# A change to a kernel

A Trainium2 kernel in raw Bass. Each change is traced through the code before it is run; then its result is given, and at the end why.

## The inputs

From the reference program:

~~~python
kernel_name = 'mk_perceiver_d1_seqx_r8_22f2fb'
~~~

The reference program's inputs, by name, type and shape:

~~~text
x: float32 [4, 128, 128]
ctx_1024: float32 [4, 2048, 128]
mask_Bx1xSxS2_if1: int32 [4, 1, 128, 2048]
L0_xattn_Wq: float32 [128, 128]
L0_xattn_bq: float32 [128]
L0_xattn_Wk: float32 [128, 128]
L0_xattn_bk: float32 [128]
L0_xattn_Wv: float32 [128, 128]
L0_xattn_bv: float32 [128]
L0_xattn_Wo: float32 [128, 128]
L0_xattn_bo: float32 [128]
L0_attn_wq: float32 [128, 128]
L0_attn_bq: float32 [128]
L0_attn_wk: float32 [128, 128]
L0_attn_bk: float32 [128]
L0_attn_wv: float32 [128, 128]
L0_attn_bv: float32 [128]
L0_ffn_W_exp: float32 [128, 512]
L0_ffn_b_exp: float32 [512]
L0_ffn_up_weights: float32 [9, 256, 2, 2]
L0_ffn_up_bias: float32 [512]
L0_ffn_down_weights: float32 [9, 256, 2, 2]
L0_ffn_W_con: float32 [512, 128]
L0_ffn_b_con: float32 [128]
L0_ffn_down_bias: float32 [128]
~~~

## The kernel

This version passes the check below. Parts that the changes do not touch are left out, as marked.

~~~python
from contextlib import ExitStack
import concourse.bass as bass
from concourse import mybir
F32 = mybir.dt.float32
BF16 = mybir.dt.bfloat16
I32 = mybir.dt.int32
ALU = mybir.AluOpType
ACT = mybir.ActivationFunctionType
AX = mybir.AxisListType
EPS = 1e-5
MAX_ROW, MROWS = 0, 3
SLOTS, FOOT = 48, 4
# ... lines 13 to 19 left out
def perceiver_block(nc, x, ctxT_in, mask, w_q, w_k, w_kh, w_v, w_o, a_wqT, a_wkT, a_wvT, w_exp, b_exp, w_low, w_high,
                    w_block, w_row, up_bias, w_conT, bias_cols, bias_rows, out, q_scratch, k_first, k_scratch, q_full, row_scratch,
                    y_scratch):
    B, S, D = x.shape
    KEYS = ctxT_in.shape[2]
    H, DK = 16, 8
    KT = KEYS // 128
    PAIRS = H // 2
    QUADS = H // 4
    G = B * QUADS
    CHUNKS = KEYS // 512
    WAVES = G * CHUNKS
    HID = w_exp.shape[1]
    HB = HID // 128
    LOW, HIGH = w_low.shape[2], w_high.shape[1]
    STAGES = LOW + HIGH
# ... lines 36 to 38 left out
    with ExitStack() as es:
# ... lines 40 to 43 left out
        def sem(name):
            return es.enter_context(nc.semaphore(name))
# ... lines 46 to 53 left out
        qf = sb("qf", [128, B * S])
        qrest = sb("qrest", [128, B * S])
        qparts = sb("qparts", [128, 3, B * S], BF16)
        ident = sb("ident", [128, 128])
        identb = sb("identb", [128, 128], BF16)
        cols = sb("cols", [128, 6])
        abq_s = sb("abq_s", [128, 1])
# ... lines 61 to 64 left out
        aq_sb, ak_sb, av_sb = (sb(n, [128, D]) for n in ("aq_sb", "ak_sb", "av_sb"))
# ... lines 66 to 87 left out
        t_xnT = sb("t_xnT", [128, S])
        s_qT = sb("s_qT", [128, S])
        s_kT = sb("s_kT", [128, S])
        s_v = sb("s_v", [128, D])
# ... lines 92 to 123 left out
        ps_a = psum("ps_a", [128, 4, 512])
        ps_c = psum("ps_c", [128, 3, 512])
        ps_o = psum("ps_o", [128, 512])
        ps_m = ps_a[:, 2, :]
        in_x, in_x1, in_wq, in_wk, in_wkh, in_wv, in_rows, in_tail = map(
            sem, ("in_x", "in_x1", "in_wq", "in_wk", "in_wkh", "in_wv", "in_rows", "in_tail"))
        in_ctx = [[sem(f"in_ctx{i}{c}") for c in range(CHUNKS)] for i in range(2)]
        in_block, in_ffn, in_row, row_out = sem("in_block"), sem("in_ffn"), sem("in_row"), sem("row_out")
        in_up, in_low, in_high, y_saved, y_back = map(sem, ("in_up", "in_low", "in_high", "y_saved", "y_back"))
        q_out = [sem("q_out0"), sem("q_out1")]
        q_in = [sem("q_in0"), sem("q_in1")]
        q_in_first = sem("q_in_first")
        k_out = [sem(f"k_out{c}") for c in range(CHUNKS)]
        k_in_first = [sem(f"k_in_first{c}") for c in range(CHUNKS)]
        k_in = [[sem(f"k_in{i}{z}") for z in range(QUADS)] for i in range(2)]
        k_in_rest = [[sem(f"k_in_rest{i}{z}") for z in range(QUADS)] for i in range(2)]
        zeros_ready = [sem("zeros_ready0"), sem("zeros_ready1")]
        ones_ready, ones_out = sem("ones_ready"), sem("ones_out")
        y_out = sem("y_out")
        dve = sem("dve_chain")
        pool = sem("pool_chain")
# ... lines 145 to 150 stand in the diff
            sem, ("k_ps", "k1_ready", "krest_ready", "k2_ready", "k3_ready", "v_ps", "v_ready", "vt_ones"))
        a_ps, a_max, pv_done = map(sem, ("a_ps", "a_max", "pv_done"))
        b_ps = [sem("b_ps0"), sem("b_ps1")]
        p_ready = [sem("p_ready0"), sem("p_ready1")]
        negmax_ready, mparts_ready, m_ps, m_ready = map(sem, ("negmax_ready", "mparts_ready", "m_ps", "m_ready"))
        oT_ready, o_ps, osum_ready, att_ready = map(sem, ("oT_ready", "o_ps", "osum_ready", "att_ready"))
        tail_ps, tail_sb, t_var, t_rs, x1v_ready, xo_ready, t_xn_ready, s_max_ready = map(
            sem, ("tail_ps", "tail_sb", "t_var", "t_rs", "x1v_ready", "xo_ready", "t_xn_ready", "s_max_ready"))
        up_b_ready, down_ready, out_bias_ready, up_ps, gelu_ready, dn_tps, w_dn_ready, dn_ps, y_ready = map(
            sem, ("up_b_ready", "down_ready", "out_bias_ready", "up_ps", "gelu_ready", "dn_tps", "w_dn_ready", "dn_ps", "y_ready"))
        mask_in = sem("mask_in")
        mask_read, low_ready, low_ps, low_read, flag_ready = map(
            sem, ("mask_read", "low_ready", "low_ps", "low_read", "flag_ready"))
        q_saved, g_in_q, g_in_mask, g_mask_read, g_k_ready, g_qh_ready, g_s_ps, g_max_ready, g_p_ready = map(
            sem, ("q_saved", "g_in_q", "g_in_mask", "g_mask_read", "g_k_ready", "g_qh_ready", "g_s_ps", "g_max_ready", "g_p_ready"))
        g_pT_ps, g_pT_ready, g_o_ps, g_o_read, g_dve = map(
            sem, ("g_pT_ps", "g_pT_ready", "g_o_ps", "g_o_read", "g_dve"))
        def chain_of(eng, s):
            n = [0]
            def link(ins, wait=True):
                n[0] += 1
                ins.then_inc(s, 1)
                if wait:
                    eng.wait_ge(s, n[0])
            return link
        LEAD = 6
        TAIL = ["turn_att", "project", "turn_x1", "qkv", "scores", "turn_p", "self_out", "turn_x2"]
# ... lines 178 to 186 left out
        for what, table in (("k", K_AT), ("v", V_AT)):
# ... lines 188 to 207 left out
        def freed_by(task):
            kind, b, what, c = task
# ... lines 210 to 223 left out
        V_BANK = (ps_a[:, 0, :], ps_a[:, 1, :], ps_o[:], ps_m)
# ... lines 225 to 232 left out
        bank_of, before, last = {}, {}, {}
# ... lines 234 to 240 left out
        give(("prep", 0, "k", 3), 3, -9)
        give(("max", 0, "max", 0), 2, -5)
        before["max", 0, "max", 0] = (qf_ready, 2)
        give(("prep", 1, "v", 3), 0, -3)
        give(("prep", 1, "k", 0), 1, -2)
# ... lines 246 to 252 left out
        for task in [("out", G - 1, "out", 0)] + [("tail", B - 1, what, 0) for what in TAIL]:
            give(task, 2, at)
        G_PREP = [("k", c) for c in range(CHUNKS)] + [("v", c) for c in range(CHUNKS)]
        general = [t for b in range(B, 2 * B) for t in [("prep", b) + p for p in G_PREP] + [("tail", b, what, 0) for what in TAIL]]
        before[general[0]] = (y_ready, B)
        for task, earlier in zip(general[1:], general):
            before[task] = freed_by(earlier)
        def k_loaded(b, z):
            return k_in[b % 2][z], 32 * (b // 2 + b % 2) + (64 if b % 2 == 0 and z > 0 else 0)
        def k_bias(b):
            return cols[:, 1:2] if b == 0 else cols[:, 5:6]
# ... lines 264 to 272 stand in the diff
        PIECES = [("blocks", 0)] + [("stage", n) for n in range(STAGES)] + [("row", 0)] + [("stage", n) for n in range(STAGES, 2 * STAGES)]
        QUOTA = ((0, 0, 0), (0, 0, 1), (0, 0, 1), (0, 0, 2), (0, 0, 2), (0, 0, 1), (0, 0, 1), (0, 0, 1), (0, 0, 1), (0, 0, 2), (0, 0, 1), (0, 0, 2), (0, 0, 2), (0, 0, 2), (0, 0, 1), (0, 0, 0))
        pieces_of, at_piece = [], 0
        for quotas in QUOTA:
            pieces_of.append([])
# ... lines 278 to 289 left out
        def put_k_first(eng, c, slot):
            eng.wait_ge(*((k3_ready, c + 1) if slot == 0 else (k1_ready, c + 1)))
            sl = slice(512 * c, 512 * c + 512)
            src = kparts[:, 0:2, sl] if slot == 0 else kparts[:, 2:3, sl].broadcast_to([128, 2, 512])
            eng.dma_start(k_first[8 * slot:8 * slot + 16, :, sl].rearrange("(i d) h k -> (d h) i k", i=2), src).then_inc(k_out[c], 16)
        def get_k_first(eng, z, c0, c1, done, heads=(0, 1)):
            eng.wait_ge(ones_ready, z + 1)
            for c in range(c0, c1):
                eng.wait_ge(k_out[c], 32)
            for row, n, r in FIRST_LOADS:
                for h in heads:
                    src = k_first[r:r + n, :, 512 * c0:512 * c1].rearrange("r (z e h) k -> r z e h k", z=QUADS, e=2)
                    at = SLOT_ROW[h] + row
                    eng.dma_start(kstack[at:at + n, 0, 2 * z:2 * z + 2, 512 * c0:512 * c1], src[:, z, :, h, :]).then_inc(done, 16)
# ... lines 304 to 322 left out
        def get_k(eng, b, z):
            for half in range(2):
                get_half(eng, b, z, half)
        def put_q(eng, i, s0, n):
# ... lines 327 to 329 left out
            eng.wait_ge(q_split, 3 * i + part + 1)
            eng.dma_start(q_scratch[DK * s0:DK * (s0 + n), :, sl].rearrange("(s d) h c -> (d h) s c", s=n),
                          qparts[:, part:part + 1, sl].broadcast_to([128, n, S * (b1 - b0)])).then_inc(q_out[i], 16)
        def get_q(eng, i, heads, p0, p1, done):
            b0, b1 = PHASES[i]
            sl = slice(S * b0, S * b1)
            eng.wait_ge(zeros_ready[i], 1)
            eng.wait_ge(q_out[i], 48)
            for h in heads:
                src = q_scratch[:, 2 * p0:2 * p1, sl].rearrange("r (p h) c -> r p h c", h=2)
                eng.dma_start(qstack[SLOT_ROW[h]:SLOT_ROW[h] + SLOTS, p0:p1, sl], src[:, :, h, :]).then_inc(done, 16)
        @block.sync
        def _(sp):
            def load_ctx(b, c):
                if b >= 2:
                    sp.wait_ge(v_ps, CHUNKS * (b - 2) + c + 1)
                    sp.wait_ge(k_ps, CHUNKS * (b - 2) + c + 1)
                sl = slice(512 * c, 512 * c + 512)
                sp.dma_start(ctxT[:, b % 2, sl], ctxT_in[b % B, :, sl]).then_inc(in_ctx[b % 2][c], 16)
# ... lines 349 to 354 stand in the diff
            sp.dma_start(wq_sb[:], w_q).then_inc(in_wq, 16)
            for c in range(1, CHUNKS):
                load_ctx(0, c)
            sp.dma_start(wv_sb[:], w_v).then_inc(in_wv, 16)
# ... lines 359 to 362 left out
            get_k_first(sp, 0, 0, 1, k_in_first[0], (0,))
            put_k_first(sp, 1, 0)
            get_q(sp, 0, (0,), 0, 2, q_in_first)
            for c in range(2, CHUNKS):
                put_k_first(sp, c, 0)
            for c in range(1, CHUNKS):
                get_k_first(sp, 0, c, c + 1, k_in_first[c], (0,))
            get_q(sp, 0, (0,), 2, PAIRS, q_in[0])
            for c in range(2):
                load_ctx(1, c)
            get_k_first(sp, 1, 0, CHUNKS, k_in[0][1], (0,))
# ... lines 374 to 376 left out
            get_k_first(sp, 2, 0, CHUNKS, k_in[0][2])
# ... lines 378 to 392 left out
            sp.dma_start(q_full, qf[:]).then_inc(q_saved, 16)
# ... lines 394 to 396 left out
            get_k(sp, 1, 1)
            sp.dma_start(up_y[:, 0, :], w_exp).then_inc(in_up, 16)
            put_chunk(2, 0)
# ... lines 400 to 402 left out
            for dst, src in ((wo_sb, w_o), (aq_sb, a_wqT), (ak_sb, a_wkT), (av_sb, a_wvT)):
                sp.dma_start(dst[:], src).then_inc(in_tail, 16)
            get_k(sp, 1, 2)
            for c in range(2, CHUNKS):
                load_ctx(3, c)
            put_chunk(2, 1)
            for b in range(2, B):
                put_ones(sp, b)
            get_k(sp, 1, 3)
            put_chunk(2, 2)
            sp.dma_start(down_y[:, STAGES % 2, :], w_conT).then_inc(in_ffn, 16)
            sp.dma_start(row_w[:], w_row).then_inc(in_ffn, 16)
            sp.dma_start(ub_col[:], up_bias).then_inc(in_ffn, 16)
            sp.wait_ge(row_out, 16)
# ... lines 417 to 430 stand in the diff
                sp.dma_start(mask_sb[:, m, :], mask[m, 0]).then_inc(mask_in, 16)
            def store(turn):
                for b in range(B):
                    sp.wait_ge(y_ready, B * turn + b + 1)
# ... lines 435 to 449 left out
        def _(gp):
            link = chain_of(gp, pool)
            link(nc.gpsimd.memset(ident[:], 0.0))
# ... lines 453 to 464 left out
            def split_third(b, c):
# ... lines 466 to 468 left out
                nc.gpsimd.tensor_tensor(kparts[:, 0, sl], krest[:, c % 2, :], kparts[:, 1, sl],
                                        ALU.subtract).then_inc(k3_ready, 1)
            def split_max(g):
# ... lines 472 to 481 left out
                nc.gpsimd.tensor_tensor(part[:, :, :, MAX_ROW + 2], mrest[:, i, :, :], part[:, :, :, MAX_ROW + 1],
                                        ALU.subtract).then_inc(mparts_ready, 1)
# ... lines 484 to 489 left out
            def load_low(turn):
                size = LOW * HID // 2
                gp.dma_start(stage_w[:].rearrange("p a w -> p (a w)")[:, 0:size],
                             w_low[turn].rearrange("q s w -> q (s w)").unsqueeze(0).broadcast_to([D // HB, HB, size])).then_inc(in_low, 16)
            def load_high(turn):
                gp.dma_start(stage_w[:].rearrange("p s w -> p (s w)"), w_high[turn].rearrange("s w -> (s w)").partition_broadcast(128)).then_inc(in_high, 16)
            def butterfly(s, y, turn, weights):
# ... lines 497 to 503 left out
                link(nc.gpsimd.tensor_tensor(va, weights[:, :, :, 0, :], first, ALU.mult), wait=False)
                link(nc.gpsimd.tensor_tensor(vb, weights[:, :, :, 1, :], second, ALU.mult))
                link(nc.gpsimd.tensor_tensor(y[:, (turn + 1) % 2, :], a, b, ALU.add))
            def stage(n):
                up = n < STAGES
# ... lines 509 to 522 left out
                link(nc.gpsimd.tensor_tensor(va, w0, first, ALU.mult), wait=False)
                link(nc.gpsimd.tensor_tensor(vb, w1, second, ALU.mult))
                nc.gpsimd.tensor_tensor(y[:, (n + 1) % 2, :], bf_a[:], bf_b[:], ALU.add).then_inc(stage_done, 1)
            def save_y(n):
                up = n == LOW
                y = (up_y if up else down_y)[:, n % 2, :]
                gp.wait_ge(stage_done, n)
                if up:
                    gp.dma_start(y_scratch[0].rearrange("q (r e) l -> r q (e l)", e=HB), y).then_inc(y_saved, 16)
                    load_high(0)
                else:
                    gp.dma_start(y_scratch[1].rearrange("q d l -> d q l"), y.rearrange("p (q l) -> p q l", q=HB)).then_inc(y_saved, 16)
                    load_low(1)
            def take_y(n):
                up = n == LOW
                y = (up_y if up else down_y)[:, n % 2, :]
                gp.wait_ge(y_saved, 16 if up else 32)
                if up:
                    gp.dma_start(y.rearrange("p (q l) -> p q l", q=HB), y_scratch[0].rearrange("q d l -> d q l")).then_inc(y_back, 16)
                else:
                    gp.dma_start(y, y_scratch[1].rearrange("q (r e) l -> r q (e l)", e=HB)).then_inc(y_back, 16)
# ... lines 544 to 587 left out
            def split_q(i):
                sl = slice(S * PHASES[i][0], S * PHASES[i][1])
                gp.wait_ge(qf_ready, i + 1)
                nc.gpsimd.tensor_copy(qparts[:, 0, sl], qf[:, sl]).then_inc(q_split, 1)
                gp.wait_ge(q_split, 3 * i + 1)
                link(nc.gpsimd.tensor_tensor(qrest[:, sl], qf[:, sl], qparts[:, 0, sl], ALU.subtract))
                nc.gpsimd.tensor_copy(qparts[:, 1, sl], qrest[:, sl]).then_inc(q_split, 1)
                gp.wait_ge(q_split, 3 * i + 2)
                nc.gpsimd.tensor_tensor(qparts[:, 2, sl], qrest[:, sl], qparts[:, 1, sl], ALU.subtract).then_inc(q_split, 1)
# ... lines 597 to 621 left out
            for g in range(G):
# ... lines 623 to 647 left out
                if g == 2:
# ... lines 649 to 651 left out
                    nc.gpsimd.tensor_tensor(xo_sb[:], x_sb[:], rows[:, 0:1, :].broadcast_to([128, B, D]), ALU.add).then_inc(xo_ready, 1)
# ... lines 653 to 662 left out
        def _(act_e):
            link = chain_of(act_e, act)
            def take(task, src):
                kind, b, what, c = task
                n = CHUNKS * b + c
                sl = slice(512 * c, 512 * c + 512)
                if what == "max":
                    act_e.wait_ge(m_ps, b + 1)
                    g_b, z = divmod(b, QUADS)
                    for h in range(2):
                        at = 64 * h + MAX_ROW
                        nc.scalar.copy(qstack[at:at + MROWS, 2 * z:2 * z + 2, S * g_b:S * g_b + S],
                                       src[at:at + MROWS, 0:128].bitcast(BF16).rearrange("m (e s) -> m e s", e=2)).then_inc(m_ready, 1)
                elif what == "k" and b >= B:
                    act_e.wait_ge(k_ps, n + 1)
                    nc.scalar.activation(g_kT[:, sl], src, ACT.Identity, bias=cols[:, 1:2]).then_inc(g_k_ready, 1)
                elif what == "v" and b >= B:
                    act_e.wait_ge(v_ps, n + 1)
                    nc.scalar.copy(g_v[:, sl], src).then_inc(v_ready, 1)
                elif what == "k":
                    act_e.wait_ge(k_ps, n + 1)
                    if b == 0:
                        act_e.wait_ge(in_wk, 32)
                    else:
                        act_e.wait_ge(k_out[c], 32 + 96 * (b - 1))
                    nc.scalar.activation(kparts[:, 2, sl], src, ACT.Identity, bias=k_bias(b)).then_inc(k1_ready, 1)
                elif what == "v":
                    act_e.wait_ge(v_ps, n + 1)
                    if b >= VT:
                        act_e.wait_ge(pv_done, CHUNKS * QUADS * (b - VT + 1))
                    nc.scalar.copy(vt[:, b % VT, 4 * c:4 * c + 4, :, 0:DK],
                                   src.rearrange("p (t h d) -> p t h d", t=4, h=H)).then_inc(v_ready, 1)
                elif kind == "tail":
                    if what in ("project", "self_out"):
                        return
                    act_e.wait_ge(tail_ps, len(TAIL) * b + TAIL.index(what) + 1)
                    if what == "turn_att":
# ... lines 700 to 705 stand in the diff
                        nc.scalar.copy(s_v[:], src[:, 2 * S:2 * S + D]).then_inc(tail_sb, 1)
                    elif what == "scores":
                        act_e.wait_ge(s_max_ready, b + 1)
                        nc.scalar.activation(s_p[:], src[:, 0:S], ACT.Exp, bias=s_negmax[:],
                                             accum_out=s_sum[:]).then_inc(tail_sb, 1)
                    elif what == "turn_p":
                        nc.scalar.copy(s_pT[:], src[:, 0:S]).then_inc(tail_sb, 1)
                    elif what == "turn_x2":
                        nc.scalar.copy(f_xnT[:, S * (b % B):S * (b % B) + S], src[:, 0:S]).then_inc(tail_sb, 1)
            def exp_half(n, e, h):
                act_e.wait_ge(b_ps[h], 2 * n + e + 1)
                if n >= PROBS and (e, h) == (0, 1):
                    act_e.wait_ge(pv_done, n - PROBS + 1)
                nc.scalar.activation(probs[:, n % PROBS, e, h, :], ring(("key", n, e, h)), ACT.Exp).then_inc(p_ready[h], 1)
            def take_outputs(g):
                act_e.wait_ge(pv_done, CHUNKS * (g + 1))
                if g >= 2:
                    act_e.wait_ge(o_ps, g - 1)
                nc.scalar.copy(oT[:, g % 2, :], ps_o[:, 0:S]).then_inc(oT_ready, 1)
            def take_xn(i):
                b0, b1 = PHASES[i]
                act_e.wait_ge(xnT_ps, i + 1)
                nc.scalar.copy(xnT[:, S * b0:S * b1], ps_o[:, S * b0:S * b1]).then_inc(xnT_ready, 1)
            act_e.dma_start(wk_sb[:], w_k).then_inc(in_wk, 16)
            act_e.dma_start(cols[:], bias_cols).then_inc(in_wk, 16)
            act_e.wait_ge(consts, 2)
            nc.scalar.activation(table_row[:], neg_half[:, 0:1], ACT.Exp)
# ... lines 733 to 753 stand in the diff
            take(("prep", 1, "v", 3), V1_BANK[3])
            take(("prep", 1, "k", 0), K1_BANK)
            for n in range(WAVES):
                g, c = divmod(n, CHUNKS)
                if (c, 0) == OUT_AT and g >= 1:
                    take_outputs(g - 1)
                ended = tasks_at(n - 1, 1) if n else []
                for task in ended:
                    if task[2] != "scores":
                        take(task, ring(task))
                exp_half(n, 0, 1)
                exp_half(n, 0, 0)
                for task in ended:
                    if task[2] == "scores":
                        take(task, ring(task))
                for task in tasks_at(n, 0):
                    if task[0] != "out":
                        take(task, ring(task))
                if (c, 1) == OUT_AT and g >= 1:
                    take_outputs(g - 1)
                exp_half(n, 1, 1)
                exp_half(n, 1, 0)
            def tail(b):
                for what in TAIL:
                    take(("tail", b, what, 0), ps_m)
            def load_table(function):
                nc.scalar.activation(table_row[:], neg_half[:, 0:1], function)
            def hidden(turn, i, j0, j1):
                b0, b1 = FFN_PHASES[i]
                sl = slice(S * b0, S * b1)
                act_e.wait_ge(up_b_ready, 1)
                for j in range(j0, j1):
                    act_e.wait_ge(up_ps, HB * (2 * turn + i) + j + 1)
# ... lines 787 to 803 stand in the diff
                for b in range(B):
                    for what, c in G_PREP:
                        take(("prep", B + b, what, c), ps_m)
                    with act_e.Fori(0, H) as h:
                        n = h + H * b + 1
                        act_e.wait_ge(g_max_ready, n)
                        nc.scalar.activation(g_s, g_s, ACT.Exp, bias=g_negmax, accum_out=g_sum).then_inc(g_p_ready, 1)
                        act_e.wait_ge(g_pT_ps, n)
                        for c in range(CHUNKS):
                            ins = nc.scalar.copy(g_pT[:, 512 * c:512 * c + 512], g_bank(c))
                        ins.then_inc(g_pT_ready, 1)
                    if b < B - 1:
                        tail(B + b)
                last_tail(1)
        @block.vector
        def _(ve):
            link = chain_of(ve, dve)
            def split_rest(b, c, src):
# ... lines 822 to 826 left out
                nc.vector.scalar_tensor_tensor(out=krest[:, c % 2, :], in0=src, scalar=k_bias(b),
                                               in1=kparts[:, 2, sl], op0=ALU.add, op1=ALU.subtract).then_inc(krest_ready, 1)
# ... lines 829 to 843 left out
            def take_sums(g):
                ve.wait_ge(o_ps, g + 1)
                b, z = divmod(g, QUADS)
                src = ring(("out", g, "out", 0))[:, 0:128].rearrange("q (j d) -> q j d", j=4)[:, :, 0:DK + 1]
                nc.vector.tensor_copy(osum[:, b % 2, 4 * z:4 * z + 4, :], src).then_inc(osum_ready, 1)
            def normalise(b):
                if b < B:
                    ve.wait_ge(osum_ready, QUADS * (b + 1))
                if b >= 1:
                    ve.wait_ge(tail_ps, len(TAIL) * (b - 1) + 1)
                i = b % 2
                link(nc.vector.reciprocal(rsum[:, i, :], osum[:, i, :, DK]))
                nc.vector.tensor_tensor(att[:].rearrange("q (h d) -> q h d", h=H), osum[:, i, :, 0:DK],
                                        rsum[:, i, :].unsqueeze(2).broadcast_to([128, H, DK]),
                                        ALU.mult).then_inc(att_ready, 1)
            def take(task, src):
                kind, b, what, c = task
# ... lines 861 to 866 stand in the diff
                    ve.wait_ge(tail_sb, len(TAIL) * b + TAIL.index("scores") + 1)
                    link(nc.vector.reciprocal(s_rsum[:], s_sum[:]))
                    ve.wait_ge(x1v_ready, b + 1)
                ve.wait_ge(tail_ps, len(TAIL) * b + TAIL.index(what) + 1)
                if what == "project":
                    if b == 0:
                        ve.wait_ge(xo_ready, 1)
                    if b >= 1:
                        ve.wait_ge(x1v_ready, b)
                    nc.vector.tensor_tensor(x1[:], src[:, 0:D], xo_sb[:, b % B, :], ALU.add).then_inc(tail_sb, 1)
                    ve.wait_ge(tail_sb, len(TAIL) * b + TAIL.index(what) + 1)
                    tail_stats(x1[:])
                elif what == "scores":
                    nc.vector.tensor_reduce(s_negmax[:], src[:, 0:S], AX.X, ALU.max, negate=True).then_inc(s_max_ready, 1)
                elif what == "self_out":
                    nc.vector.scalar_tensor_tensor(out=x2[:, b % B, :], in0=src[:, 0:D], scalar=s_rsum[:], in1=x1v[:],
                                                   op0=ALU.mult, op1=ALU.add).then_inc(tail_sb, 1)
                    ve.wait_ge(tail_sb, len(TAIL) * b + TAIL.index(what) + 1)
                    tail_stats(x2[:, b % B, :])
            def tail_stats(src):
                link(nc.vector.bn_stats(t_stats[:], src))
                link(nc.vector.bn_aggr(t_mom[:], t_stats[:]))
                nc.vector.tensor_scalar_add(t_mom[:, 1:2], t_mom[:, 1:2], EPS).then_inc(t_var, 1)
            def tail_norm(b, second):
                ve.wait_ge(t_rs, 2 * b + second + 1)
                nc.vector.tensor_scalar(t_xn[:], x2[:, b % B, :] if second else x1[:], t_mom[:, 0:1], t_rstd[:],
                                        ALU.subtract, ALU.mult).then_inc(t_xn_ready, 1)
# ... lines 894 to 904 left out
                nc.vector.tensor_scalar(flag[:], flag_f[:], 0.0, None, ALU.is_equal).then_inc(flag_ready, 1)
            def take_q(i):
                sl = slice(S * PHASES[i][0], S * PHASES[i][1])
                ve.wait_ge(q_ps, i + 1)
# ... lines 909 to 919 stand in the diff
                b0, b1 = PHASES[i]
                ve.wait_ge((in_x, in_x1)[i], 16)
                for b in range(b0, b1):
                    link(nc.vector.bn_stats(stats[:, b, :], x_sb[:, b, :]), wait=(b == b1 - 1))
                for b in range(b0, b1):
                    link(nc.vector.bn_aggr(moments[:, b, :], stats[:, b, :]), wait=(b == b1 - 1))
                nc.vector.tensor_scalar_add(moments[:, b0:b1, 1], moments[:, b0:b1, 1], EPS).then_inc(var_ready, 1)
            def norm_x(i):
                b0, b1 = PHASES[i]
                ve.wait_ge(rstd_ready, i + 1)
                for b in range(b0, b1):
                    nc.vector.tensor_scalar(xn[:, b, :], x_sb[:, b, :], moments[:, b, 0:1], rstd[:, b:b + 1],
                                            ALU.subtract, ALU.mult).then_inc(xn_ready, 1)
# ... lines 933 to 954 left out
            for n in range(WAVES):
# ... lines 956 to 980 left out
                for task in tasks_at(n, 1):
                    if task[0] == "tail":
                        take(task, ring(task))
                    elif task[0] == "ffn":
                        ve.wait_ge(dn_tps, 1)
                        nc.vector.tensor_copy(xnT[:].rearrange("l (q r e) -> l e r q", q=HB, e=HB), ring(task).rearrange("l (e r q) -> l e r q", q=HB, e=HB)).then_inc(w_dn_ready, 1)
# ... lines 987 to 990 left out
            def tail(b):
# ... lines 992 to 998 left out
            def result(turn, b):
                ve.wait_ge(dn_ps, B * turn + b + 1)
                nc.vector.tensor_tensor(y_sb[:, b, :], DOWN_BANK[b][:, 0:D], x2b[:, b, :], ALU.add).then_inc(y_ready, 1)
# ... lines 1002 to 1051 left out
        def _(pe):
            def put(task, dst, piece=0, pieces=1):
                kind, b, what, c = task
                n = CHUNKS * b + c
                last = piece == pieces - 1
                if what == "out":
                    pe.wait_ge(oT_ready, b + 1)
                    nc.tensor.transpose(dst[:, 0:128], oT[:, b % 2, :], ident[:]).then_inc(o_ps, 1)
# ... lines 1060 to 1069 left out
                elif what == "k":
# ... lines 1071 to 1078 left out
                    ins = nc.tensor.matmul(dst[:, at], weights[:], ctxT[:, b % 2, 512 * c:512 * c + 512][:, at], start=True, stop=True)
                    if last:
                        ins.then_inc(k_ps, 1)
                elif what == "v":
                    pe.wait_ge(in_ctx[b % 2][c], 16 * (b // 2 + 1))
                    pe.wait_ge(in_wv, 16)
                    for t in range(4 // pieces * piece, 4 // pieces * (piece + 1)):
                        key = 512 * c + 128 * t
                        ins = nc.tensor.matmul(dst[:, 128 * t:128 * t + 128], ctxT[:, b % 2, key:key + 128], wv_sb[:],
# ... lines 1088 to 1090 left out
                elif what == "turn_att":
                    pe.wait_ge(att_ready, b + 1)
                    nc.tensor.transpose(dst[:, 0:S], att[:], ident[:]).then_inc(tail_ps, 1)
                elif what == "project":
                    pe.wait_ge(in_tail, 64)
                    nc.tensor.matmul(dst[:, 0:D], attT[:], wo_sb[:], start=True, stop=True).then_inc(tail_ps, 1)
                elif what in ("turn_x1", "turn_x2"):
                    pe.wait_ge(t_xn_ready, 2 * b + 1 + (what == "turn_x2"))
# ... lines 1099 to 1105 stand in the diff
                elif what == "turn_p":
                    nc.tensor.transpose(dst[:, 0:S], s_p[:], ident[:]).then_inc(tail_ps, 1)
                elif what == "self_out":
                    nc.tensor.matmul(dst[:, 0:D], s_pT[:], s_v[:], start=True, stop=True).then_inc(tail_ps, 1)
# ... lines 1110 to 1116 stand in the diff
                g, c = divmod(m, CHUNKS)
                b, z = divmod(g, QUADS)
                p = 2 * z + e
                if (e, h) == (0, 0):
                    if g == 0:
                        if c == 0:
                            pe.wait_ge(ones_ready, 1)
                            pe.wait_ge(q_in_first, 32)
                        pe.wait_ge(k_in_first[c], 64)
                    elif c == 0:
                        if g == 1:
                            pe.wait_ge(q_in[0], 32)
                        if b < 2:
                            pe.wait_ge(ones_ready, QUADS * b + z + 1)
# ... lines 1131 to 1141 left out
            def by_key(n, e, h):
# ... lines 1143 to 1148 left out
                dst = ring(("key", n, e, h))
# ... lines 1150 to 1154 left out
                ins.then_inc(b_ps[h], 1)
            def pair_by_key(n, e):
# ... lines 1157 to 1162 left out
                for t in range(4):
                    key = 512 * c + 128 * t
                    for h in (1, 0):
# ... lines 1166 to 1168 left out
                        if t == 3:
                            ins.then_inc(b_ps[h], 1)
# ... lines 1171 to 1200 left out
            def keep_clock(n, dst):
                for i in range(n):
                    nc.tensor.transpose(dst.bitcast(BF16), identb[:], identb[:])
            pe.wait_ge(consts, 1)
            keep_clock(WARM, ps_a[:, 0, 0:64])
            put(("prep", 0, "k", 0), K_BANK[0])
# ... lines 1207 to 1209 left out
            for c in range(1, CHUNKS):
                put(("prep", 0, "k", c), K_BANK[c])
            pe.wait_ge(xnT_ready, 1)
            for c in range(3):
                put(("prep", 0, "v", c), V_BANK[c])
            pe.wait_ge(qf_ready, 1)
            put(("prep", 0, "v", 3), V_BANK[3])
            pe.wait_ge(v_ready, 1)
            keep_clock(FILL, ps_a[:, 0, 0:64])
            pe.wait_ge(krest_ready, CHUNKS)
            for m in range(LEAD):
                for e in range(2):
                    for h in range(2):
                        by_query(m, e, h)
                    if (m, e) == (0, 1):
                        pe.wait_ge(v_ready, 3)
                        turn_xn(1)
# ... lines 1227 to 1232 stand in the diff
                        pe.wait_ge(v_ready, 2)
                        put(("prep", 1, "v", 1), V1_BANK[1])
                    elif (m, e) == (4, 0):
                        pe.wait_ge(xnT_ready, 2)
                        put(("prep", 1, "v", 2), V1_BANK[2])
                    elif (m, e) == (4, 1):
                        put_shared(("max", 0, "max", 0))
                    elif (m, e) == (5, 0):
                        pe.wait_ge(v_ready, CHUNKS + 1)
                        put(("prep", 1, "v", 3), V1_BANK[3])
                    elif (m, e) == (5, 1):
                        pe.wait_ge(v_ready, CHUNKS + 2)
                        put(("prep", 1, "k", 0), K1_BANK)
                    else:
                        keep_clock(HOLD, ps_a[:, 3, 0:64])
# ... lines 1248 to 1270 left out
            def tail(b):
                for what in TAIL:
                    put_shared(("tail", b, what, 0))
            def up(turn, i, j):
                b0, b1 = FFN_PHASES[i]
                pe.wait_ge(tail_sb, len(TAIL) * (B * turn + b1))
                if (turn, i) == (0, 0):
                    pe.wait_ge(a_max, 4 * WAVES)
                nc.tensor.matmul(UP_BANK[j][:, S * b0:S * b1], up_y[:, STAGES % 2, 128 * j:128 * j + 128],
                                 f_xnT[:, S * b0:S * b1], start=True, stop=True).then_inc(up_ps, 1)
            def down(turn, b):
# ... lines 1282 to 1284 left out
                if (turn, b) == (0, 2):
                    pe.wait_ge(low_read, 1)
                for j in range(HB):
                    pe.wait_ge(gelu_ready, HB * (2 * turn + i) + j + 1)
                    ins = nc.tensor.matmul(DOWN_BANK[b][:, 0:D], f_h[:, j, S * b:S * b + S], w_dn[:, j, :],
# ... lines 1290 to 1299 stand in the diff
                        up(turn, 0, 2)
                    elif what == "project":
                        up(turn, 0, 3)
                    elif what == "turn_x1":
# ... lines 1304 to 1306 left out
                    elif what == "scores":
# ... lines 1308 to 1311 left out
                    if turn == 0 and what in ("project", "qkv"):
                        keep_clock(KEEP, ps_c[:, 0, 0:64])
                for j in range(HB):
                    up(turn, 1, j)
                pe.wait_ge(tail_sb, len(TAIL) * (B * turn + B))
# ... lines 1317 to 1344 left out
def kernel(**inputs):
# ... lines 1346 to 1391 left out
    q_scratch = nc.dram_tensor("q_scratch", (48, heads, shape[0] * shape[1]), BF16).ap()
    k_first = nc.dram_tensor("k_first", (32, heads, keys), BF16).ap()
# ... lines 1394 to 1400 left out
~~~

## The check

Each version is built for the chip and then run in the instruction-level simulator with its race detector on. The run must end, and the outputs must be finite and agree with the reference within bounds. A version can fail by a data race, a semaphore race, a deadlock, NaN or inf, wrong values, a read of memory that it has not written, or a refusal by the build. The simulator fills memory that was never written with NaN and refuses most reads of bytes that still belong to an earlier tile.

## Change 1, to the kernel above

~~~diff
--- before.py
+++ after.py
@@ -145,6 +145,8 @@
         act = sem("act_chain")
         stage_done = sem("stage_done")
         consts = sem("consts")
+        s_qk_ready = sem("s_qk_ready")
+        q_rest_ready = sem("q_rest_ready")
         var_ready, rstd_ready, xn_ready, xnT_ps, xnT_ready, q_ps, qf_ready, q_split = map(
             sem, ("var_ready", "rstd_ready", "xn_ready", "xnT_ps", "xnT_ready", "q_ps", "qf_ready", "q_split"))
         k_ps, k1_ready, krest_ready, k2_ready, k3_ready, v_ps, v_ready, vt_ones = map(
@@ -264,9 +266,10 @@
         def ring(task):
             return ps_a[:, bank_of[task], :]
         PHASES = ((0, 1), (1, B))
-        WARM, FILL, HOLD, KEEP = 24, 70, 6, 12
+        WARM, FILL, HOLD, KEEP = 24, 28, 6, 12
         UP_BANK = (ps_c[:, 0, :], ps_c[:, 1, :], ps_c[:, 2, :], ps_a[:, 3, :])
         DOWN_BANK = (ps_a[:, 0, :], ps_a[:, 1, :], ps_o[:], ps_m)
+        LAST_K_BANK = ps_a[:, 1, :]
         FFN_PHASES = ((0, B - 1), (B - 1, B))
         def g_bank(c):
             return K_BANK[c]
@@ -349,6 +352,9 @@
             def put_chunk(b, c):
                 for part in range(3):
                     put_k(sp, b, c, part)
+            def after_keys(n):
+                for h in range(2):
+                    sp.wait_ge(b_ps[h], 2 * n)
             sp.dma_start(x_sb[:, 0, :], x[0]).then_inc(in_x, 16)
             load_ctx(0, 0)
             sp.dma_start(x_sb[:, 1:B, :], x[1:B].rearrange("b s d -> s b d")).then_inc(in_x1, 16)
@@ -417,14 +423,16 @@
             sp.dma_start(row_y[:, 0, :], row_scratch.rearrange("o (p c) -> c (o p)", c=BLOCK),
                          allow_slow_non_contiguous=True).then_inc(in_row, 16)
             put_chunk(2, 3)
-            for b in range(2, B):
-                for h in range(2):
-                    sp.wait_ge(b_ps[h], 2 * CHUNKS * QUADS * (b - 1))
-                for z in range(QUADS):
-                    get_k(sp, b, z)
-                if b + 1 < B:
-                    for c in range(CHUNKS):
-                        put_chunk(b + 1, c)
+            for z in range(QUADS):
+                after_keys(CHUNKS * QUADS + 1 + 2 * z)
+                get_k(sp, 2, z)
+                if z >= 2:
+                    put_chunk(3, z - 2)
+            for c in range(2, CHUNKS):
+                put_chunk(3, c)
+            for z in range(QUADS):
+                after_keys(2 * CHUNKS * QUADS + 4 + 3 * z)
+                get_k(sp, 3, z)
             for h in range(2):
                 sp.wait_ge(b_ps[h], 2 * CHUNKS * QUADS * (B - 1))
             for m in range(B):
@@ -700,6 +708,9 @@
                         nc.scalar.activation(attT[:], src[:, 0:S], ACT.Identity, bias=cols[:, 2:3]).then_inc(tail_sb, 1)
                     elif what == "turn_x1":
                         nc.scalar.copy(t_xnT[:], src[:, 0:S]).then_inc(tail_sb, 1)
+                    elif what == "qkv" and b % B == B - 1:
+                        nc.scalar.activation(s_qT[:], src[:, 0:S], ACT.Identity, bias=abq_s[:], scale=float(D) ** -0.5).then_inc(s_qk_ready, 1)
+                        nc.scalar.copy(s_v[:], src[:, 2 * S:2 * S + D]).then_inc(tail_sb, 1)
                     elif what == "qkv":
                         link(nc.scalar.activation(s_qT[:], src[:, 0:S], ACT.Identity, bias=abq_s[:], scale=float(D) ** -0.5), wait=False)
                         link(nc.scalar.activation(s_kT[:], src[:, S:2 * S], ACT.Identity, bias=cols[:, 4:5]), wait=False)
@@ -733,21 +744,26 @@
             take(("prep", 0, "k", 0), K_BANK[0])
             take_xn(0)
             put_k_first(act_e, 0, 2)
+            act_e.wait_ge(qf_ready, 1)
+            nc.scalar.copy(qparts[:, 0, 0:S], qf[:, 0:S]).then_inc(q_split, 1)
+            act_e.wait_ge(q_rest_ready, 1)
+            nc.scalar.copy(qparts[:, 1, 0:S], qrest[:, 0:S]).then_inc(q_split, 1)
             for c in range(1, CHUNKS):
                 take(("prep", 0, "k", c), K_BANK[c])
                 put_k_first(act_e, c, 2)
+                if c == CHUNKS - 2:
+                    get_k_first(act_e, 0, 0, 1, k_in_first[0], (1,))
+            get_q(act_e, 0, (1,), 0, 2, q_in_first)
             link(nc.scalar.mul(abq_s[:], cols[:, 3:4], float(D) ** -0.5))
             act_e.wait_ge(vt_ones, 1)
-            take(("prep", 0, "v", 0), V_BANK[0])
-            get_k_first(act_e, 0, 0, 1, k_in_first[0], (1,))
-            get_q(act_e, 0, (1,), 0, 2, q_in_first)
-            for c in range(1, CHUNKS):
+            for c in range(CHUNKS):
                 take(("prep", 0, "v", c), V_BANK[c])
-            for c in range(1, CHUNKS):
+            for c in range(1, CHUNKS - 1):
                 get_k_first(act_e, 0, c, c + 1, k_in_first[c], (1,))
+            take_xn(1)
+            get_k_first(act_e, 0, CHUNKS - 1, CHUNKS, k_in_first[CHUNKS - 1], (1,))
             get_q(act_e, 0, (1,), 2, PAIRS, q_in[0])
             get_k_first(act_e, 1, 0, CHUNKS, k_in[0][1], (1,))
-            take_xn(1)
             for c in range(3):
                 take(("prep", 1, "v", c), V1_BANK[c])
             take(("max", 0, "max", 0), ps_m)
@@ -787,17 +803,16 @@
                     nc.scalar.activation(f_h[:, j, sl], UP_BANK[j][:, sl], ACT.Gelu,
                                          bias=up_bcol[:, j:j + 1]).then_inc(gelu_ready, 1)
             def last_tail(turn):
-                hidden(turn, 0, 0, 1)
                 for what in TAIL:
                     take(("tail", B * turn + B - 1, what, 0), ps_m)
                     if what == "turn_att":
-                        hidden(turn, 0, 1, HB)
+                        hidden(turn, 0, 0, HB)
                         load_table(ACT.Exp)
                     elif what == "turn_p":
                         load_table(ACT.Gelu)
                 hidden(turn, 1, 0, HB)
+            take_outputs(G - 1)
             load_table(ACT.Gelu)
-            take_outputs(G - 1)
             last_tail(0)
             with masked(act_e):
                 act_e.wait_ge(y_out, 16 * B)
@@ -861,6 +876,10 @@
                 if what == "k" and b < B:
                     split_rest(b, c, src)
                     return
+                if kind == "tail" and what == "qkv" and b % B == B - 1:
+                    ve.wait_ge(tail_ps, len(TAIL) * b + TAIL.index(what) + 1)
+                    nc.vector.tensor_scalar_add(s_kT[:], LAST_K_BANK[:, 0:S], cols[:, 4:5]).then_inc(s_qk_ready, 1)
+                    return
                 if kind != "tail" or what not in ("project", "scores", "self_out"):
                     return
                 if what == "self_out":
@@ -909,11 +928,8 @@
                 nc.vector.tensor_scalar(qf[:, sl], ps_m[:, sl], cols[:, 0:1], float(DK) ** -0.5, ALU.add, ALU.mult).then_inc(qf_ready, 1)
             def split_q(i):
                 sl = slice(S * PHASES[i][0], S * PHASES[i][1])
-                ve.wait_ge(qf_ready, i + 1)
-                nc.vector.tensor_copy(qparts[:, 0, sl], qf[:, sl]).then_inc(q_split, 1)
                 ve.wait_ge(q_split, 3 * i + 1)
-                link(nc.vector.tensor_tensor(qrest[:, sl], qf[:, sl], qparts[:, 0, sl], ALU.subtract))
-                nc.vector.tensor_copy(qparts[:, 1, sl], qrest[:, sl]).then_inc(q_split, 1)
+                nc.vector.tensor_tensor(qrest[:, sl], qf[:, sl], qparts[:, 0, sl], ALU.subtract).then_inc(q_rest_ready, 1)
                 ve.wait_ge(q_split, 3 * i + 2)
                 nc.vector.tensor_tensor(qparts[:, 2, sl], qrest[:, sl], qparts[:, 1, sl], ALU.subtract).then_inc(q_split, 1)
             def stats_x(i):
@@ -1099,7 +1115,8 @@
                     nc.tensor.transpose(dst[:, 0:S], t_xn[:], ident[:]).then_inc(tail_ps, 1)
                 elif what == "qkv":
                     nc.tensor.matmul(dst[:, 0:S], aq_sb[:], t_xnT[:], start=True, stop=True)
-                    nc.tensor.matmul(dst[:, S:2 * S], ak_sb[:], t_xnT[:], start=True, stop=True)
+                    k_dst = LAST_K_BANK[:, 0:S] if b % B == B - 1 else dst[:, S:2 * S]
+                    nc.tensor.matmul(k_dst, ak_sb[:], t_xnT[:], start=True, stop=True)
                     nc.tensor.matmul(dst[:, 2 * S:2 * S + D], t_xnT[:], av_sb[:], start=True, stop=True).then_inc(tail_ps, 1)
                 elif what == "scores":
                     nc.tensor.matmul(dst[:, 0:S], s_qT[:], s_kT[:], start=True, stop=True).then_inc(tail_ps, 1)
@@ -1110,7 +1127,9 @@
             def put_shared(task, dst=ps_m, piece=0, pieces=1):
                 if piece == 0:
                     pe.wait_ge(*before[task])
-                if task[0] == "tail" and task[2] != TAIL[0]:
+                if task[2] == "scores" and task[1] % B == B - 1:
+                    pe.wait_ge(s_qk_ready, 2 * (task[1] // B + 1))
+                elif task[0] == "tail" and task[2] != TAIL[0]:
                     pe.wait_ge(tail_sb, len(TAIL) * task[1] + TAIL.index(task[2]))
                 put(task, dst, piece, pieces)
             def by_query(m, e, h):
@@ -1227,6 +1246,7 @@
                     elif (m, e) == (1, 1):
                         pe.wait_ge(v_ready, 4)
                         project_q(1)
+                        keep_clock(HOLD, ps_a[:, 3, 0:64])
                     elif (m, e) == (2, 1):
                         put(("prep", 1, "v", 0), V1_BANK[0])
                     elif (m, e) == (3, 0):
@@ -1290,10 +1310,10 @@
                                            start=(j == 0), stop=(j == HB - 1))
                 ins.then_inc(dn_ps, 1)
             def last_tail(turn):
-                up(turn, 0, 0)
                 if turn == 0:
                     put_shared(("out", G - 1, "out", 0))
-                up(turn, 0, 1)
+                for j in range(2):
+                    up(turn, 0, j)
                 for what in TAIL:
                     put_shared(("tail", B * turn + B - 1, what, 0))
                     if what == "turn_att":
~~~

### Trace

1. Hunks in order.
   - Two new semaphores, `s_qk_ready` and `q_rest_ready`.
   - `FILL` goes from 70 to 28, and `LAST_K_BANK` names ps_a bank 1.
   - SP: `after_keys`, and new waits and order for `get_k` of b=2 and b=3 and `put_chunk(3, ...)` (kstack, k_scratch, b_ps).
   - Act: the last tail's qkv writes s_qT and s_v only. In the prologue Act makes q parts 0 and 1, and the k/q loads and `take_xn(1)` move.
   - Act `last_tail`: `hidden` j=0 and `take_outputs` move.
   - Vector: s_kT comes from `LAST_K_BANK`; `split_q` keeps the two subtractions.
   - PE: `k_dst`, a new scores wait, an extra `keep_clock` at (1,1), and out before up.

2. Semaphore total. The printed list sums to about 130 plus two, against 256 in the Trainium skill's overview. Closed.

3. q split. Act waits qf_ready 1, copies part 0 over 0:S, q_split=1. Vector waits q_split 1, writes qrest, q_rest_ready=1. Act waits for it and writes part 1, q_split=2. Vector waits 2 and writes part 2, q_split=3. Vector dropped its own qf_ready wait and its link. Does it still see its qrest write as complete? Act's second copy waits q_rest_ready, and q_split 2 follows it, so the wait at 2 covers both. PHASES[0] is (0,1), so the column ranges match. Phase 1 has its own `split_q` on GpSimd, whose first increment waits qf_ready 2; Vector produces that in `take_q(1)`. The call order is in left-out lines, but nothing in the diff alters it.

4. Can Act's early qf_ready wait deadlock? Act has already done `take(("prep", 0, "k", 0))` and `take_xn(0)`, so k1_ready=1 and xnT_ready=1. PE fills K_BANK 1 to 3 without waiting on Act's reads of them. qf_ready 1 needs PE's projection and Vector's `take_q(0)`. A stall arises only if Vector runs `split_rest(0, 1)` before `take_q(0)`; those lines (933 to 954) are left out and remain a residual risk.

5. Moved loads. `get_k_first(..., 0, 0, 1, ..., (1,))` now follows c=2. It needs ones_ready 1 and k_out[0]=32, from Act's slot 2 put and SP's slot 0 put gated by k3_ready 1, a chunk 0 value. `get_q` needs q_out[0]=48, from parts 0 to 2, with no dependence on v_ready. PE waits k_in_first[0] at 64 and q_in_first at 32; SP and Act still each give their half.

6. `take_xn(1)` now precedes the chunk 3 load. It needs xnT_ps 2, which PE issues at (m,e)=(0,1) after v_ready 3. PE has then needed only k_in_first[0] and q_in_first, both issued. Chunk 3 is first needed at m=3. All four v takes precede it, so v_ready 3 arrives. No cycle.

7. Extra `keep_clock` at (1,1) writes ps_a[:, 3, 0:64]. The else branch writes the same columns at (1,0) and (2,0). PE issued nothing else there in the printed code between them, and krest_ready 4 was waited before the loop. V1 puts start at (2,1). Closed.

8. SP keys. CHUNKS=4, QUADS=4, 16 waves per batch, two b_ps increments per head per wave. For b=2 the waits are at 17, 19, 21, 23 waves; slot 0's b=0 readers end at wave 15. With LEAD=6, b=2 quad z is first queried at m=32+4z, during wave 26+4z: 26, 30, 34, 38. Each wait is met before that. For b=3 the waits are 36, 39, 42, 45 against first queries at waves 42, 46, 50, 54, and b=1's readers of slot 1 end at wave 31. No cycle from these.

9. `put_chunk(3, 0)` is now issued before `get_k(sp, 2, 3)`. Can it overwrite k_scratch rows of b=2? The printed order already has `put_chunk(2, 0)` before `get_k(sp, 1, 2)`, so adjacent batches must have separate scratch regions. If regions go by parity, b=1's reads were queued earlier and the new put comes later than before. `put_chunk(3, 0)` must complete its k waits before wave 38; all of b=3's keys are needed by wave 42, and the prep slots are in left-out lines.

10. Last qkv. PE writes q and v to ps_m and k to ps_a bank 1. Earlier key scores in bank 1 were read by Act's exps; PE's wait tail_sb 27 comes from later work on Act's queue, so these reads are done. Vector reads bank 1 after tail_ps 28 and writes s_kT; Act writes s_qT. Scores wait s_qk_ready 2 (turn 0) or 4 (turn 1), one from each engine per turn. PE reading s_kT of the batch before is finished, since tail_ps 28 follows it. PSUM source and per-partition scalar are legal on Vector.

11. The scores matmul writes ps_m[:, 0:S] while Act may still read ps_m[:, 2S:2S+D] into s_v, since s_qk_ready precedes that copy. The Trainium skill's PSUM page makes same bank and quadrant on two engines a collision even on disjoint columns. The tail_sb wait was replaced. However `put_shared` still runs `pe.wait_ge(*before[task])` first. The last tail's tasks are given to bank 2 in order. The general ones use `freed_by(earlier)` explicitly, and `give` keeps `before` and `last` per bank. The preceding task is qkv, whose release after Act's copy is tail_sb 28 (60 in turn 1). The bodies are left out, but a release wait of this form covers the copy.

12. Bank 1 is also DOWN_BANK[1]. A `down(turn, 1)` placed after scores follows s_qk_ready, so Vector's read has ended. One placed in the unseen turn_x1 branch would clash; lines 1304 to 1306 are left out. Vector's qkv call relies on its tail calling `take` for every TAIL entry, which the filter on `what` suggests.

13. Last tail order. PE does out, up 0, up 1, turn_att; Act does take_outputs, turn_att, then hidden 0 to 3. Up 3 follows project, which needs tail_sb 25, given before hidden. UP banks are distinct for each j. The Gelu and Exp loads still precede their uses.

14. The riskiest new access is the scores write into ps_m beside Act's s_v read, which the remaining `before[task]` wait closes. Bank 1 against the down matmuls comes next. No certain fault appears; the forecast is a pass, with doubt left by unseen orders.

Verdict before the run: it passes the check (chance of passing: 76 in 100).

### Result

The version failed with a data race.

~~~text
PsumBankConflict: PSUM bank conflict (core 0): PE WRITE(ps_c) and the earlier Activation READ(ps_c) both use PSUM bank 4, partitions 0-31, and nothing orders them: the earlier instruction is Activation instruction #387 and engine PE is only synchronized with Activation instructions through #386.
Prior Instruction I-1787 : ACT Activation wait:S[up_ps]>=1 out=[dt.float32@probs_set:[[4096, 128], [1, 384]]] in=[dt.float32@ps_c_set:[[1536, 128], [1, 384]], dt.float32@up_bcol_set:[[4, 128], [1, 1]], 1, 0] func=ActivationFunctionType.Gelu  update:S[gelu_ready]++1
Current Instruction I-6988 :  PE Matmult out=[dt.bfloat16@ps_c_set:[[3072, 128], [1, 128]]] in=[dt.bfloat16@identb_set:[[128, 128], [1, 128]], dt.bfloat16@identb_set:[[128, 128], [1, 128]]] start_tensor_calc=True stop_tensor_calc=True is_transpose=True tile_size=(128, 128) tile_position=(0, 0) 
~~~

## Trying a fix

The message pairs Act's Gelu (instruction I-1787, Activation #387, wait up_ps >= 1) reading ps_c bank 4 with a PE bf16 identity transpose (I-6988) writing it. The Gelu is `hidden` with j=0 in turn 0 on `UP_BANK[0]`, that is `ps_c[:, 0, :]`; the transpose is `keep_clock(KEEP, ps_c[:, 0, 0:64])`. After `project`, PE has only waited tail_sb 25, given by Act's turn_att activation, #386. Formerly `hidden(turn, 0, 0, 1)` stood before turn_att, so that wait covered it. The change's `hidden(turn, 0, 0, HB)` puts all four Gelus after turn_att. PE needs the first gelu_ready increment before `keep_clock`. Waiting there keeps Act's new order. The `keep_clock` after qkv already follows tail_sb 27, which Act gives after all four Gelus.

~~~diff
--- before.py
+++ after.py
@@ -1331,4 +1331,5 @@
                             down(turn, b)
                     if turn == 0 and what in ("project", "qkv"):
+                        pe.wait_ge(gelu_ready, 1)
                         keep_clock(KEEP, ps_c[:, 0, 0:64])
                 for j in range(HB):
~~~

gelu_ready 1 is attached to the Gelu that reads bank 4, so the transposes follow it; later increments come from the same engine in order. No cycle appears: that Gelu needs up_ps 1, turn_att and up_b_ready, and Act formerly waited up_b_ready even before turn_att. Up 3 is issued ahead of the new wait. What remains is a hidden second fault, such as bank 1 against the down matmuls or the scores write beside the s_v read. A pass is likely. Chance of passing: 87 in 100.

The patched version passed the check.

The run confirms that `pe.wait_ge(gelu_ready, 1)` orders the transposes after the j=0 read and adds no deadlock; it does not test the chip, where the patched version was not run. The patch cures the fault and keeps the order Act got from the change. The transposes can no longer run before the first Gelu ends, and that freedom was the fault. Before the call after "qkv" the same wait is already met. The check asks for no other mending, but the order of the scores write after the `s_v` read, and of the down matmuls on bank 1, rests on left-out lines.

## Why change 1 failed

An increment on a ScalarE compute instruction vouches for that instruction, for the compute the engine ran before it (not for DMAs it issued) and for what the engine had waited for, but for nothing behind it in the queue, which is strict FIFO. With `hidden(turn, 0, 0, 1)` ahead of the TAIL loop, the "turn_att" increment covered the j=0 read without a wait of its own.

The Trainium skill's PSUM page makes a TensorE write and a ScalarE read in one bank and quadrant at the same time a hardware error, and the transposes could overwrite columns 0 to 63 before Gelu reads them. A chip could report that error or return wrong values; the failing version was not run on one.

The trace in hindsight. Step 13 went wrong. It states the decisive fact, "needs tail_sb 25, given before hidden", but uses it only to rule out a deadlock. It then says "UP banks are distinct for each j" and never lists the other writer of `UP_BANK[0]`, the unchanged clock-keeping call under `if turn == 0 and what in ("project", "qkv"):`. Step 7 checked only the newly added `keep_clock` call.

Step 14 inherits the error: "No certain fault appears" is false, and neither of the two places it ranked riskiest is the one reported. Step 11 closed the `s_v` read by inferring a release value from `freed_by`, whose body is left out and whose use is printed only for the general tasks; neither the failing version nor the patched version drew a report on that pair. Step 9 ends without a finding.

The count of `tail_sb` 25, 27 and 28 and of `tail_ps` 28 holds.

To carry over. When a PSUM access moves past an instruction whose semaphore increment used to cover it, list every later access by another engine to the same bank and quadrant, unchanged clock-keeping transposes included, and check that each one is still ordered after the moved access.
